# A change to a kernel

A Trainium2 kernel in Tile for eight cores. Each change is traced through the code before it is run; then its result is given, and at the end why.

## The inputs

From the reference program:

~~~python
kernel_name = 'mk_adj_resnorm_d2_adj_r2_051084'
~~~

The reference program's inputs, by name, type and shape, before any split over the cores:

~~~text
x: bfloat16 [128, 128, 512]
adj: bfloat16 [128, 128, 128]
L0_gnn_Wq: bfloat16 [512, 512]
L0_gnn_Wk: bfloat16 [512, 512]
L0_gnn_Wv: bfloat16 [512, 512]
L0_gnn_Wo: bfloat16 [512, 512]
L1_gnn_router_w: bfloat16 [512, 4]
L1_gnn_router_b: bfloat16 [4]
L1_gnn_expert_w: bfloat16 [4, 512, 512]
L1_gnn_bn_gamma: bfloat16 [4, 512]
L1_gnn_bn_beta: bfloat16 [4, 512]
~~~

## The kernel

This version passes the check below.

~~~python
from contextlib import nullcontext
from concourse import mybir
import concourse.bass as bass
from concourse.masks import make_identity
from concourse.libnrt import PhysicalAddress, logical_to_physical_core_id
from concourse.replica_groups import get_dma_mask_from_physical
F32 = mybir.dt.float32
BF = mybir.dt.bfloat16
I32 = mybir.dt.int32
ACT = mybir.ActivationFunctionType
OP = mybir.AluOpType
AX = mybir.AxisListType
NB = 16
G = 4
NH = 16
HD = 32
D = 512
N = 128
PIECES = (1,) * 16
SCALE = D ** -0.5
GROUPS = [list(range(8))]
def input_shard_spec():
    c = ("core_a", "core_b", "hbm")
    return {"x": (c, None, None), "adj": (c, None, None)}
def kernel(tc, ins, outs):
    nc = tc.nc
    x_d, adj_d, out_d = ins["x"], ins["adj"], outs[0]
    with tc.sbuf_pool(name="per", bufs=1) as per:
        x1 = [per.tile([128, D], BF, name=f"x1_{b}") for b in range(NB)]
        ob = [per.tile([128, D], BF, name=f"ob_{b}") for b in range(NB)]
        ident = per.tile([128, 128], BF, name="ident")
        make_identity(nc, ident[:])
        idx_i = per.tile([128, NB], I32, name="idx_i")
        stat_sb = per.tile([128, 37], F32, name="stat_sb")
        flag = per.tile([1, 1], I32, name="flag")
        gam = per.tile([128, 4, 4], BF, name="gam")
        bet = per.tile([128, 4, 4], BF, name="bet")
        gat = per.tile([128, 8, 37], F32, name="gat")
        eps = per.tile([128, 1], F32, name="eps")
        nc.gpsimd.memset(eps[:], 1e-5)
        nc.gpsimd.memset(stat_sb[:], 0.0)
        for safe in (False, True):
            if safe:
                rv = nc.values_load(flag[0:1, 0:1], min_val=0, max_val=1)
            with tc.If(rv != 0) if safe else nullcontext():
                phase1(tc, nc, ins, x1, ob, ident, idx_i, stat_sb, gam, bet, gat, safe)
                phase2(tc, nc, out_d, x1, ob, ident, idx_i, gam, bet, gat, eps, None if safe else flag)
def phase1(tc, nc, ins, x1, ob, ident, idx_i, stat_sb, gam, bet, gat, safe):
    x_d, adj_d = ins["x"], ins["adj"]
    with (
        tc.sbuf_pool(name="c1", bufs=1) as c1,
        tc.sbuf_pool(name="wk", bufs=2) as wk,
        tc.sbuf_pool(name="sm", bufs=4) as sm,
        tc.psum_pool(name="pw", bufs=8) as pw,
    ):
        xs = []
        wn = {}
        wT = {}
        for nm in ("Wq", "Wk", "Wv", "Wo"):
            if safe:
                wn[nm] = c1.tile([128, 4, D], BF, name=f"n{nm}")
            wT[nm] = c1.tile([128, 4, D], BF, name=f"t{nm}")
        ew = c1.tile([128, 4 * 4 * D], BF, name="ew")
        rw = c1.tile([128, 4, 4], BF, name="rw")
        rb = c1.tile([128, 4], BF, name="rb")
        io4 = c1.tile([128, G, 4], F32, name="io4")
        mhalf = c1.tile([128, 1], F32, name="mhalf")
        o128 = c1.tile([128, 1], BF, name="o128")
        ohall = c1.tile([128, NB, 4], BF, name="ohall")
        rbm = c1.tile([128, 4], BF, name="rbm")
        o1 = c1.tile([128, 128], BF, name="o1")
        vt = [c1.tile([128, NH, HD + 1], BF, name=f"v{i}") for i in range(4)]
        adj_all = c1.tile([128, NB, N], BF, name="adj_all") if safe else None
        aT = c1.tile([128, NB, N], BF, name="aT")
        xaT = {}
        def load_x(g):
            t = c1.tile([128, G, D], BF, name=f"x_{g}")
            sl = slice(g * G, g * G + G)
            nc.sync.dma_start(out=t[:], in_=x_d[sl].rearrange("b n d -> n b d"))
            xs.extend(t[:, i, :] for i in range(G))
        def load_small():
            with nc.allow_non_contiguous_dma("small parameter loads"):
                nc.scalar.dma_start(out=rw[:], in_=ins["L1_gnn_router_w"].rearrange("(c p) e -> p c e", p=128))
                nc.scalar.dma_start(out=rb[:], in_=ins["L1_gnn_router_b"][:].partition_broadcast(128))
        def load_expert():
            for e in range(4):
                nc.sync.dma_start(out=ew[:, e * 2048:(e + 1) * 2048].rearrange("p (c k) -> p c k", c=4),
                                  in_=ins["L1_gnn_expert_w"][e].rearrange("(c p) k -> p c k", p=128))
            with nc.allow_non_contiguous_dma("small parameter loads"):
                for e in range(4):
                    nc.sync.dma_start(out=gam[:, e, :], in_=ins["L1_gnn_bn_gamma"][e].rearrange("(c p) -> p c", p=128))
                    nc.sync.dma_start(out=bet[:, e, :], in_=ins["L1_gnn_bn_beta"][e].rearrange("(c p) -> p c", p=128))
        def crossbar_x(g):
            xaT[g] = c1.tile([128, 4, G * N], BF, name=f"xaT{g}")
            nc.sync.dma_start_transpose(out=xaT[g][:], in_=x_d[g * G:g * G + G].rearrange("b n d -> (b n) d"))
        def crossbar_adj(g):
            nc.sync.dma_start_transpose(out=aT[:, g * G:g * G + G, :].rearrange("p b n -> p (b n)"),
                                        in_=adj_d[g * G:g * G + G].rearrange("b n m -> (b n) m"))
        def crossbar_w(nm):
            nc.sync.dma_start_transpose(out=wT[nm][:], in_=ins["L0_gnn_" + nm][:, :])
        load_small()
        if safe:
            for g in range(NB // G):
                load_x(g)
            nc.sync.dma_start(out=adj_all[:], in_=adj_d[:].rearrange("b n m -> n b m"))
            for nm in wn:
                nc.sync.dma_start(out=wn[nm][:], in_=ins["L0_gnn_" + nm].rearrange("(c p) i -> p c i", p=128))
            load_expert()
        else:
            crossbar_x(0)
            for nm in ("Wq", "Wk", "Wv"):
                crossbar_w(nm)
            crossbar_adj(0)
            crossbar_w("Wo")
            crossbar_x(1)
            load_x(0)
            crossbar_adj(1)
            load_x(1)
            for g in (2, 3):
                crossbar_x(g)
                crossbar_adj(g)
            load_x(2)
            load_x(3)
            load_expert()
        nc.gpsimd.memset(mhalf[:], -0.5)
        nc.gpsimd.memset(o128[:], 1.0 / 128)
        for v in vt:
            nc.gpsimd.memset(v[:, :, HD:HD + 1], 1.0)
        for g in range(G):
            for e in range(4):
                nc.gpsimd.memset(io4[:, g, e:e + 1], float(e - 4))
        nc.gpsimd.memset(o1[:], 1.0)
        nc.gpsimd.tensor_scalar(out=rbm[:], in0=rb[:], scalar1=1.0 / 128, scalar2=None, op0=OP.mult)
        def transpose_w(nm, oc):
            pt = pw.tile([128, 4, 128], BF, name="pt", tag="w")
            for ic in range(4):
                nc.tensor.transpose(pt[:, ic, :], wn[nm][:, oc, ic * 128:(ic + 1) * 128], ident[:])
            nc.vector.tensor_copy(wT[nm][:, :, oc * 128:(oc + 1) * 128], pt[:])
        rsall = c1.tile([128, NB, NH], F32, name="rsall")
        E = c1.tile([128, NB, N], BF, name="E")
        qT, kT, pt_, ot_, zT_ = {}, {}, {}, {}, {}
        def xT(b):
            g, i = divmod(b, G)
            if i == 0:
                xaT[g] = wk.tile([128, 4, G * N], BF, name="xaT", bufs=2)
            pt = pw.tile([128, 4, N], BF, name="pt", tag="w")
            for c in range(4):
                nc.tensor.transpose(pt[:, c, :], xs[b][:, c * 128:(c + 1) * 128], ident[:])
            nc.vector.tensor_copy(xaT[g][:, :, i * N:(i + 1) * N], pt[:])
        def adjT(g):
            sl = slice(g * G, g * G + G)
            pt = pw.tile([128, G, N], BF, name="pt", tag="w")
            for i in range(G):
                nc.tensor.transpose(pt[:, i, :], adj_all[:, g * G + i, :], ident[:])
            nc.vector.tensor_copy(aT[:, sl, :], pt[:])
        def expE(g):
            sl = slice(g * G, g * G + G)
            nc.scalar.activation(E[:, sl, :], aT[:, sl, :], ACT.Exp, scale=2.0)
        def qk(g, c, which):
            dst, nm = ((qT, "Wq"), (kT, "Wk"))[which]
            if c == 0:
                dst[g] = wk.tile([128, 4, G * N], BF, name="qT" if which == 0 else "kT")
            pp = pw.tile([128, D], F32, name="pp", tag="w")
            for k in range(4):
                nc.tensor.matmul(pp[:], wT[nm][:, k, c * 128:(c + 1) * 128], xaT[g][:, k, :], start=(k == 0), stop=(k == 3))
            nc.scalar.copy(dst[g][:, c, :], pp[:])
        def vproj(b):
            g, i = divmod(b, G)
            v = vt[b % 4]
            pv = pw.tile([128, D], F32, name="pv", tag="w")
            for k in range(4):
                nc.tensor.matmul(pv[:], xaT[g][:, k, i * N:(i + 1) * N], wT["Wv"][:, k, :], start=(k == 0), stop=(k == 3))
            nc.scalar.copy(v[:, :, 0:HD], pv[:].rearrange("p (h d) -> p h d", h=NH))
        def scores(b):
            g, i = divmod(b, G)
            sl = slice(i * N, (i + 1) * N)
            s4 = [pw.tile([128, 4, N], F32, name=f"s{j}", tag="w") for j in range(4)]
            for c in range(4):
                for j in range(4):
                    pr = slice(32 * j, 32 * j + 32)
                    nc.tensor.matmul(s4[j][:, c, :], kT[g][pr, c, sl], qT[g][pr, c, sl], start=True, stop=True, skip_group_check=True)
            p = pt_[b] = wk.tile([128, NH, N], BF, name="p", bufs=3)
            for j in range(4):
                nc.scalar.activation(p[:, j * 4:j * 4 + 4, :], s4[j][:], ACT.Exp, scale=SCALE)
            for half in range(2):
                hs = slice(half * 8, half * 8 + 8)
                nc.vector.tensor_tensor(out=p[:, hs, :], in0=p[:, hs, :], in1=E[:, b, :].unsqueeze(1).to_broadcast([128, 8, N]), op=OP.mult)
        def pv(b):
            p, v = pt_[b], vt[b % 4]
            ot = ot_[b] = wk.tile([128, NH, HD], BF, name="ot", bufs=3)
            for hf in range(2):
                o = pw.tile([128, 8, HD + 1], F32, name="o", tag="w")
                for q in range(8):
                    h = hf * 8 + q
                    nc.tensor.matmul(o[:, q, :], p[:, (h % 4) * 4 + h // 4, :], v[:, h, :], start=True, stop=True, skip_group_check=True)
                rs = rsall[:, b, hf * 8:hf * 8 + 8].unsqueeze(2)
                nc.vector.reciprocal(rs, o[:, :, HD:HD + 1])
                nc.vector.tensor_tensor(out=ot[:, hf * 8:hf * 8 + 8, :], in0=o[:, :, 0:HD], in1=rs.to_broadcast([128, 8, HD]), op=OP.mult)
        def oTr(b):
            otf = ot_[b][:].rearrange("p h d -> p (h d)")
            po = pw.tile([128, 4, N], BF, name="po", tag="w")
            for c in range(4):
                nc.tensor.transpose(po[:, c, :], otf[:, c * 128:(c + 1) * 128], ident[:])
            oT = ot_[b] = wk.tile([128, 4, N], BF, name="oT")
            nc.vector.tensor_copy(oT[:], po[:])
        def wo_ln(b, act=False, pe_res=False):
            oT = ot_[b]
            pa = pw.tile([128, D], F32, name="pa", tag="w")
            if pe_res:
                nc.tensor.matmul(pa[:], ident[:], xs[b], start=True, stop=False)
            for c in range(4):
                nc.tensor.matmul(pa[:], oT[:, c, :], wT["Wo"][:, c, :], start=(c == 0 and not pe_res), stop=(c == 3))
            if pe_res:
                h_ = pa
            else:
                h_ = wk.tile([128, D], F32, name="h_")
                nc.vector.tensor_tensor(out=h_[:], in0=pa[:], in1=xs[b], op=OP.add)
            bs = sm.tile([128, 6], F32, name="bs")
            nc.vector.bn_stats(bs[:], h_[:])
            mv = sm.tile([128, 2], F32, name="mv")
            nc.vector.bn_aggr(mv[:], bs[:])
            ve = sm.tile([128, 1], F32, name="ve")
            nc.gpsimd.tensor_scalar(out=ve[:], in0=mv[:, 1:2], scalar1=1e-5, scalar2=None, op0=OP.add)
            rstd = sm.tile([128, 1], F32, name="rstd")
            nc.gpsimd.tensor_tensor(out=rstd[:], in0=ve[:], in1=mhalf[:], op=OP.pow)
            if act:
                nm = sm.tile([128, 1], F32, name="nm")
                nc.vector.tensor_scalar(out=nm[:], in0=mv[:, 0:1], scalar1=rstd[:], scalar2=-1.0, op0=OP.mult, op1=OP.mult)
                nc.scalar.activation(x1[b][:], h_[:], ACT.Identity, scale=rstd[:], bias=nm[:])
            else:
                nc.vector.tensor_scalar(out=x1[b][:], in0=h_[:], scalar1=mv[:, 0:1], scalar2=rstd[:], op0=OP.subtract, op1=OP.mult)
        def attn_safe(b):
            g, i = divmod(b, G)
            sl = slice(i * N, (i + 1) * N)
            v = vt[b % 4]
            ot = ot_[b] = wk.tile([128, NH, HD], BF, name="ot", bufs=3)
            a2 = wk.tile([128, N], F32, name="a2", bufs=1)
            nc.vector.tensor_scalar(out=a2[:], in0=adj_all[:, b, :], scalar1=2.0, scalar2=None, op0=OP.mult)
            for j in range(4):
                s4 = pw.tile([128, 4, N], F32, name="s4", tag="w")
                pr = slice(32 * j, 32 * j + 32)
                for c in range(4):
                    nc.tensor.matmul(s4[:, c, :], qT[g][pr, c, sl], kT[g][pr, c, sl], start=True, stop=True, skip_group_check=True)
                lg = wk.tile([128, 4, N], F32, name="lg", bufs=1)
                nc.vector.scalar_tensor_tensor(out=lg[:], in0=s4[:], scalar=SCALE, in1=a2[:].unsqueeze(1).to_broadcast([128, 4, N]),
                                               op0=OP.mult, op1=OP.add)
                mx = sm.tile([128, 4, 1], F32, name="mx_s")
                mn = sm.tile([128, 4, 1], F32, name="mn_s")
                nc.vector.tensor_reduce(out=mx[:], in_=lg[:], axis=AX.X, op=OP.max)
                nc.vector.tensor_reduce(out=mn[:], in_=lg[:], axis=AX.X, op=OP.min)
                nc.vector.tensor_tensor(out=lg[:], in0=lg[:], in1=mx[:].to_broadcast([128, 4, N]), op=OP.subtract)
                nc.vector.tensor_tensor(out=mx[:], in0=mx[:], in1=mn[:], op=OP.subtract)
                nz = sm.tile([128, 4, 1], F32, name="nz_s")
                nc.vector.tensor_scalar(out=nz[:], in0=mn[:], scalar1=0.0, scalar2=None, op0=OP.not_equal)
                nc.vector.tensor_scalar(out=mx[:], in0=mx[:], scalar1=0.0, scalar2=None, op0=OP.not_equal)
                nc.vector.tensor_tensor(out=nz[:], in0=nz[:], in1=mx[:], op=OP.max)
                pe_ = wk.tile([128, 4, N], BF, name="pe_", bufs=1)
                nc.scalar.activation(pe_[:], lg[:], ACT.Exp)
                sr = sm.tile([128, 4, 1], F32, name="sr_s")
                nc.vector.tensor_reduce(out=sr[:], in_=pe_[:], axis=AX.X, op=OP.add)
                nc.vector.reciprocal(sr[:], sr[:])
                nc.vector.tensor_tensor(out=sr[:], in0=sr[:], in1=nz[:], op=OP.mult)
                pT = pw.tile([128, 4, N], BF, name="pT", tag="w")
                for c in range(4):
                    nc.tensor.transpose(pT[:, c, :], pe_[:, c, :], ident[:])
                ps = wk.tile([128, 4, N], BF, name="ps", bufs=1)
                nc.vector.tensor_copy(ps[:], pT[:])
                o = pw.tile([128, 4, HD + 1], F32, name="o_s", tag="w")
                for c in range(4):
                    nc.tensor.matmul(o[:, c, :], ps[:, c, :], v[:, c * 4 + j, :], start=True, stop=True, skip_group_check=True)
                nc.vector.tensor_tensor(out=ot[:].rearrange("p (c j) d -> p j c d", j=4)[:, j], in0=o[:, :, 0:HD], in1=sr[:].to_broadcast([128, 4, HD]), op=OP.mult)
        def guard():
            bad = c1.tile([128, 2, NB * NH], F32, name="bad")
            rf = rsall[:].rearrange("p b h -> p (b h)")
            lo, hi = (1 - 1e-5) / 128, (1 + 1e-5) / 128
            nc.gpsimd.tensor_scalar(out=bad[:, 0, :], in0=rf, scalar1=2.0 ** -100, scalar2=2.0 ** 30, op0=OP.max, op1=OP.min)
            nc.gpsimd.tensor_scalar(out=bad[:, 1, :], in0=rf, scalar1=lo, scalar2=hi, op0=OP.max, op1=OP.min)
            nc.vector.tensor_tensor(out=bad[:, 0, :], in0=bad[:, 0, :], in1=rf, op=OP.not_equal)
            nc.vector.tensor_tensor(out=bad[:, 1, :], in0=bad[:, 1, :], in1=rf, op=OP.is_equal)
            b2 = sm.tile([128, 2], F32, name="b2")
            nc.vector.tensor_reduce(out=b2[:, 0:1], in_=bad[:], axis=AX.XY, op=OP.add)
            nc.vector.tensor_reduce(out=b2[:, 1:2], in_=amx[:], axis=AX.X, op=OP.max)
            nc.vector.tensor_scalar(out=b2[:, 1:2], in0=b2[:, 1:2], scalar1=13.5, scalar2=None, op0=OP.is_gt)
            nc.vector.tensor_tensor(out=b2[:, 0:1], in0=b2[:, 0:1], in1=b2[:, 1:2], op=OP.add)
            pf = pw.tile([1, 1], F32, name="pf", tag="w")
            nc.tensor.matmul(pf[:], b2[:, 0:1], o1f[:, 0:1], start=True, stop=True)
            nc.vector.tensor_copy(stat_sb[0:1, 36:37], pf[:])
        amx = c1.tile([128, NB // G], F32, name="amx")
        o1f = c1.tile([128, 128], F32, name="o1f")
        nc.gpsimd.memset(o1f[:], 1.0)
        def guard_E(g):
            nc.vector.tensor_reduce(out=amx[:, g:g + 1], in_=aT[:, g * G:g * G + G, :].rearrange("p b n -> p (b n)"),
                                    axis=AX.X, op=OP.max, apply_absolute_value=True)
        R = 2
        xh_ = {}
        def rA(b0):
            pr = pw.tile([128, R, 4], F32, name="pr", tag="w")
            for i in range(R):
                for c in range(4):
                    nc.tensor.matmul(pr[:, i, c:c + 1], x1[b0 + i][:, c * 128:(c + 1) * 128], o128[:], start=True, stop=True, skip_group_check=True)
            pd = sm.tile([128, R, 4, 4], F32, name="pd")
            nc.vector.tensor_tensor(out=pd[:], in0=pr[:, :, 0:4].unsqueeze(2).to_broadcast([128, R, 4, 4]),
                                    in1=rw[:].rearrange("p c e -> p e c").unsqueeze(1).to_broadcast([128, R, 4, 4]), op=OP.mult)
            ps = xh_[b0] = sm.tile([128, R, 4], F32, name="ps")
            nc.vector.tensor_reduce(out=ps[:], in_=pd[:], axis=AX.X, op=OP.add)
        def rB(b0):
            pr = pw.tile([128, R, 4], F32, name="ps_", tag="w")
            nc.tensor.matmul(pr[:], o1[:], rbm[:].unsqueeze(1).to_broadcast([128, R, 4]), start=True, stop=False, skip_group_check=True)
            nc.tensor.matmul(pr[:], o1f[:], xh_[b0][:], start=False, stop=True, skip_group_check=True)
            sl = slice(b0, b0 + R)
            mx = sm.tile([128, R, 1], F32, name="mx")
            nc.vector.tensor_reduce(out=mx[:], in_=pr[:], axis=AX.X, op=OP.max)
            eq = sm.tile([128, R, 4], F32, name="eq")
            nc.vector.tensor_tensor(out=eq[:], in0=pr[:], in1=mx[:].to_broadcast([128, R, 4]), op=OP.is_ge)
            nc.vector.tensor_tensor(out=eq[:], in0=eq[:], in1=io4[:, 0:R, :], op=OP.mult)
            am = sm.tile([128, R, 1], F32, name="am")
            nc.vector.tensor_reduce(out=am[:], in_=eq[:], axis=AX.X, op=OP.min)
            nc.vector.tensor_scalar(out=idx_i[:, sl], in0=am[:].rearrange("p g o -> p (g o)"), scalar1=4.0, scalar2=3.0, op0=OP.add, op1=OP.min)
            nc.vector.tensor_tensor(out=ohall[:, sl, :], in0=io4[:, 0:R, :], in1=am[:].to_broadcast([128, R, 4]), op=OP.is_equal)
        def router(b0):
            rA(b0)
            rB(b0)
        def zt(b):
            pz = pw.tile([128, 4, N], F32, name="pz", tag="w")
            for c in range(4):
                nc.tensor.matmul(pz[:, c, :], x1[b][:, c * 128:(c + 1) * 128], aT[:, b, :], start=True, stop=True, skip_group_check=True)
            zT_[b] = wk.tile([128, 4, N], BF, name="zT", bufs=13)
            nc.scalar.copy(zT_[b][:], pz[:])
        def moe(b):
            ev = nc.tensor.value_load(idx_i[0:1, b:b + 1], min_val=0, max_val=3)
            if b == NB - 1:
                sq = sq_[b] = wk.tile([128, D], BF, name="sq", bufs=7)
                for hf in range(2):
                    cs = slice(hf * 256, hf * 256 + 256)
                    pu = pw.tile([128, 256], F32, name="puh", tag="w")
                    for c in range(4):
                        nc.tensor.matmul(pu[:], zT_[b][:, c, :], ew[:, bass.ds(ev * 2048 + c * 512 + hf * 256, 256)], start=(c == 0), stop=(c == 3))
                    nc.vector.tensor_copy(ob[b][:, cs], pu[:])
                    nc.vector.tensor_tensor(out=sq[:, cs], in0=ob[b][:, cs], in1=ob[b][:, cs], op=OP.mult)
                return
            pu = pw.tile([128, D], F32, name="pu", tag="w")
            for c in range(4):
                nc.tensor.matmul(pu[:], zT_[b][:, c, :], ew[:, bass.ds(ev * 2048 + c * 512, 512)], start=(c == 0), stop=(c == 3))
            sq = sq_[b] = wk.tile([128, D], BF, name="sq", bufs=7)
            if b < NB - 3:
                nc.scalar.copy(ob[b][:], pu[:])
            else:
                nc.vector.tensor_copy(ob[b][:], pu[:])
            nc.scalar.activation(sq[:], ob[b][:], ACT.Square)
        sq_ = {}
        def stats(b):
            st = pw.tile([128, 4, 2, 4], F32, name="st", tag="w")
            for q, src in enumerate((ob[b], sq_[b])):
                for c in range(4):
                    nc.tensor.matmul(st[:, c, q, :], src[:, c * 128:(c + 1) * 128], ohall[:, b, :], start=True, stop=True, skip_group_check=True)
            acc = stat_sb[:, 0:32]
            sf = st[:].rearrange("p c t e -> p (c t e)")
            if b == 0:
                nc.vector.tensor_copy(acc, sf)
            else:
                nc.vector.tensor_tensor(out=acc, in0=acc, in1=sf, op=OP.add)
        def finish():
            nc.vector.tensor_reduce(out=stat_sb[:, 32:36], in_=ohall[:].rearrange("p b e -> p e b"), axis=AX.X, op=OP.add)
        def safe_order():
            for nm in ("Wq", "Wk", "Wv", "Wo"):
                for c in range(4):
                    transpose_w(nm, c)
            for g in range(NB // G):
                adjT(g)
                for i in range(G):
                    xT(g * G + i)
                for c in range(4):
                    qk(g, c, 0)
                    qk(g, c, 1)
                for b in range(g * G, g * G + G):
                    vproj(b)
                    attn_safe(b)
                    oTr(b)
                    wo_ln(b)
                    if b % R == R - 1:
                        router(b - R + 1)
                        for a in range(b - R + 1, b + 1):
                            zt(a)
                            moe(a)
                            stats(a)
        wz = c1.tile([128, D], BF, name="wz")
        nc.vector.memset(wz[:], 0.0)
        def warm(n):
            pd = pw.tile([128, D], F32, name="pd", tag="w")
            for _ in range(n):
                nc.tensor.matmul(pd[:], wz[:, 0:128], wz[:], start=True, stop=True, skip_group_check=True)
        def on(f, b, *a):
            if 0 <= b < NB:
                f(b, *a)
        def fast_order():
            warm(14)
            for c in range(4):
                qk(0, c, 0)
            for c in range(4):
                qk(0, c, 1)
            expE(0)
            vproj(0)
            LZ, LM = 3, 12
            for t in range(NB - 1):
                g, i = divmod(t, G)
                scores(t)
                if t < NB - G:
                    qk(g + 1, i, 0)
                on(oTr, t - 2)
                on(pv, t - 1)
                on(vproj, t + 1)
                on(wo_ln, t - 2, True)
                ra = t >= LZ and (t - LZ) % R == R - 1
                if ra:
                    rA(t - LZ - R + 1)
                if t < NB - G:
                    qk(g + 1, i, 1)
                else:
                    moe(t - LM)
                    on(stats, t - LM - 1)
                if i == 2 and g < 3:
                    expE(g + 1)
                on(zt, t - LZ)
                if ra:
                    rB(t - LZ - R + 1)
                if i == 3 or t == 13:
                    guard_E(g)
            scores(15)
            oTr(13)
            pv(14)
            moe(3)
            stats(2)
            zt(12)
            wo_ln(13, True)
            oTr(14)
            moe(4)
            pv(15)
            stats(3)
            wo_ln(14, True, True)
            moe(5)
            oTr(15)
            rA(12)
            zt(13)
            moe(6)
            stats(4)
            wo_ln(15, True, True)
            rB(12)
            for b in range(7, 9):
                moe(b)
                stats(b - 2)
            zt(14)
            guard()
            for b in range(9, 11):
                moe(b)
                stats(b - 2)
            rA(14)
            zt(15)
            moe(11)
            stats(9)
            rB(14)
            for b in range(12, 16):
                moe(b)
                stats(b - 2)
            stats(14)
            stats(15)
            warm(6)
        (safe_order if safe else fast_order)()
        with tc.collective(replica_groups=GROUPS, shared_outs=[gat[:]], sems=1, alternate_barrier_sems=safe) as cc:
            finish()
            inc = cc.remote_dma_broadcast_einops(gat[:], stat_sb[:], remote_sem=cc.sems[0], repeat="R p f -> S p R f")
            cc.wait_inc(cc.sems[0], inc, acquire=[gat[:]])
def phase2(tc, nc, out_d, x1, ob, ident, idx_i, gam, bet, gat, eps, flag):
    with (
        tc.sbuf_pool(name="c2", bufs=1) as c2,
        tc.sbuf_pool(name="land", bufs=1) as lp,
        tc.sbuf_pool(name="w2", bufs=3) as w2,
        tc.psum_pool(name="p2", bufs=1) as p2,
    ):
        land = [lp.tile([128, 7, w, D], BF, name=f"land{j}") for j, w in enumerate(PIECES)]
        evs = [None if b < 2 else nc.vector.value_load(idx_i[0:1, b:b + 1], min_val=0, max_val=3) for b in range(NB)]
        sums = c2.tile([128, 37], F32, name="sums")
        nc.vector.tensor_reduce(out=sums[:], in_=gat[:].rearrange("p r f -> p f r"), axis=AX.X, op=OP.add)
        rc = c2.tile([128, 4], F32, name="rc")
        nc.vector.tensor_scalar(out=rc[:], in0=sums[:, 32:36], scalar1=float(N), scalar2=1.0, op0=OP.mult, op1=OP.max)
        nc.vector.reciprocal(rc[:], rc[:])
        m_ = c2.tile([128, 4, 2, 4], F32, name="m_")
        nc.vector.tensor_tensor(out=m_[:].rearrange("p c t e -> p (c t) e"), in0=sums[:, 0:32].rearrange("p (q e) -> p q e", e=4), in1=rc[:].unsqueeze(1).to_broadcast([128, 8, 4]), op=OP.mult)
        var = c2.tile([128, 4, 4], F32, name="var")
        nc.vector.tensor_tensor(out=var[:], in0=m_[:, :, 0], in1=m_[:, :, 0], op=OP.mult)
        nc.vector.tensor_tensor(out=var[:], in0=m_[:, :, 1], in1=var[:], op=OP.subtract)
        sd = c2.tile([128, 4, 4], F32, name="sd")
        nc.scalar.activation(sd[:], var[:], ACT.Sqrt, bias=eps[:])
        nc.vector.reciprocal(sd[:], sd[:])
        A = c2.tile([128, 4, 4], BF, name="A")
        Bt = c2.tile([128, 4, 4], F32, name="Bt")
        Bb = c2.tile([128, 4, 4], BF, name="Bb")
        nc.vector.tensor_tensor(out=A[:], in0=sd[:], in1=gam[:].rearrange("p e c -> p c e"), op=OP.mult)
        nc.vector.tensor_tensor(out=Bt[:], in0=m_[:, :, 0], in1=A[:], op=OP.mult)
        nc.vector.tensor_tensor(out=Bb[:], in0=bet[:].rearrange("p e c -> p c e"), in1=Bt[:], op=OP.subtract)
        first = []
        for b in range(2):
            ev = nc.tensor.value_load(idx_i[0:1, b:b + 1], min_val=0, max_val=3)
            for src in (A, Bb):
                pt = p2.tile([128, D], F32, name="pt", tag="t", bufs=8)
                for c in range(4):
                    nc.tensor.matmul(pt[:, c * 128:(c + 1) * 128], src[:, c, bass.ds(ev, 1)].to_broadcast([128, 128]), ident[:],
                                     start=True, stop=True, skip_group_check=True)
                first.append(pt)
        if flag is not None:
            nc.vector.tensor_scalar(out=flag[:], in0=sums[0:1, 36:37], scalar1=0.0, scalar2=None, op0=OP.not_equal)
        res = [w2.tile([128, w, D], BF, name=f"res{j}", bufs=1) for j, w in enumerate(PIECES)]
        slot = [(j, i) for j, w in enumerate(PIECES) for i in range(w)]
        def finish_batch(b):
            t = w2.tile([128, D], BF, name="t", bufs=2)
            nc.vector.tensor_tensor(out=t[:], in0=ob[b][:], in1=tabs[0][:, bass.ds(evs[b] * D, D)] if b >= 2 else first[2 * b][:], op=OP.mult)
            nc.vector.tensor_tensor(out=t[:], in0=t[:], in1=tabs[1][:, bass.ds(evs[b] * D, D)] if b >= 2 else first[2 * b + 1][:], op=OP.add)
            r = t
            if b < 2:
                nc.vector.scalar_tensor_tensor(out=r[:], in0=t[:], scalar=0.0, in1=x1[b][:], op0=OP.max, op1=OP.add)
            else:
                y = w2.tile([128, D], BF, name="y")
                nc.scalar.activation(y[:], t[:], ACT.Relu)
                nc.vector.tensor_tensor(out=r[:], in0=y[:], in1=x1[b][:], op=OP.add)
            bs = w2.tile([128, 6], F32, name="bs")
            nc.vector.bn_stats(bs[:], r[:])
            mv = w2.tile([128, 2], F32, name="mv")
            nc.vector.bn_aggr(mv[:], bs[:])
            s2 = w2.tile([128, 1], F32, name="s2")
            nc.scalar.activation(s2[:], mv[:, 1:2], ACT.Sqrt, bias=eps[:])
            nc.vector.reciprocal(s2[:], s2[:])
            j, i = slot[b]
            nc.vector.tensor_scalar(out=res[j][:, i, :], in0=r[:], scalar1=mv[:, 0:1], scalar2=s2[:], op0=OP.subtract, op1=OP.mult)
        tabs = []
        finish_batch(0)
        for q, src in enumerate((A, Bb)):
            tab = c2.tile([128, 4 * D], BF, name=f"tab{q}")
            for e in range(4):
                pt = p2.tile([128, D], F32, name="pt", tag="t", bufs=8)
                for c in range(4):
                    nc.tensor.matmul(pt[:, c * 128:(c + 1) * 128], src[:, c, e:e + 1].to_broadcast([128, 128]), ident[:],
                                     start=True, stop=True, skip_group_check=True)
                nc.scalar.copy(tab[:, e * D:(e + 1) * D], pt[:])
            tabs.append(tab)
        for b in range(1, NB):
            finish_batch(b)
        n_p = len(PIECES)
        with tc.collective(replica_groups=GROUPS, shared_outs=[l[:] for l in land], sems=n_p) as cc:
            for arm in tc.SwitchCoreId([mybir.EngineType.Pool, mybir.EngineType.SP], n=256):
                rank = arm.logical % 8
                base = arm.logical - rank
                if rank == 0:
                    cc.wait_entry_barrier(synchronizes=[l[:] for l in land])
                    b0 = 0
                    for j, w in enumerate(PIECES):
                        tot = 0
                        for r_ in range(1, 8):
                            sp = logical_to_physical_core_id(base + r_, arm.node_id_4)
                            tot += bin(get_dma_mask_from_physical(sp, arm.pa.phys)).count("1")
                        cc.wait_inc(cc.sems[j], tot, acquire=[land[j][:]])
                        nc.sync.dma_start(out=out_d[b0:b0 + w].rearrange("b n d -> n b d"), in_=res[j][:])
                        assert w == 1
                        nc.sync.dma_start(out=out_d[:].rearrange("(r b) n d -> n r b d", b=NB)[:, 1:8, b0, :], in_=land[j][:, :, 0, :])
                        b0 += w
                else:
                    t_ = PhysicalAddress.from_phys(logical_to_physical_core_id(base, arm.node_id_4), arm.node_id_4)
                    mask = get_dma_mask_from_physical(arm.pa.phys, t_.phys)
                    for j in range(n_p):
                        cc.remote_dma(land[j][:, rank - 1], res[j][:], remote_sem=cc.sems[j], pid=t_.pnc,
                                      routing_id=t_.rid, dma_engine_mask=mask)
~~~

## The check

Each version is built for the chip and then run in the instruction-level simulator with its race detector on. The run must end, and the outputs must be finite and agree with the reference within bounds. A version can fail by a data race, a semaphore race, a deadlock, NaN or inf, wrong values, a read of memory that it has not written, or a refusal by the build. The simulator fills memory that was never written with NaN and refuses most reads of bytes that still belong to an earlier tile. Tile gives a tile its slot at its first write; tiles of one tag take their slots in the order in which the code first writes them, while other ready work may be reordered; a deadlock over slots is found when the kernel is built. The race detector takes semaphore waits and drains, with what follows from them, as order. Queue order serves between TensorE's matmuls and transposes, except in the row-tile case below; on another engine it does not order a compute instruction's write after an earlier compute instruction's read, whatever the distance. It also counts as data races, when nothing orders them, two engines on one PSUM bank and 32-partition quadrant, reads included; two matmuls from different row tiles of one tiling mode into one bank and quadrant; and two Pool instructions in which different Q7 cores both read or both write the same 16 partitions, the cores being counted from each operand's start partition. A wait on an engine's compute instruction covers its earlier compute instructions. Most reads of SBUF or PSUM bytes last written under another tensor's name are refused, padding included.

## Change 1, to the kernel above

~~~diff
--- before.py
+++ after.py
@@ -86,10 +86,6 @@
             for e in range(4):
                 nc.sync.dma_start(out=ew[:, e * 2048:(e + 1) * 2048].rearrange("p (c k) -> p c k", c=4),
                                   in_=ins["L1_gnn_expert_w"][e].rearrange("(c p) k -> p c k", p=128))
-            with nc.allow_non_contiguous_dma("small parameter loads"):
-                for e in range(4):
-                    nc.sync.dma_start(out=gam[:, e, :], in_=ins["L1_gnn_bn_gamma"][e].rearrange("(c p) -> p c", p=128))
-                    nc.sync.dma_start(out=bet[:, e, :], in_=ins["L1_gnn_bn_beta"][e].rearrange("(c p) -> p c", p=128))
         def crossbar_x(g):
             xaT[g] = c1.tile([128, 4, G * N], BF, name=f"xaT{g}")
             nc.sync.dma_start_transpose(out=xaT[g][:], in_=x_d[g * G:g * G + G].rearrange("b n d -> (b n) d"))
@@ -119,6 +115,8 @@
             for g in (2, 3):
                 crossbar_x(g)
                 crossbar_adj(g)
+            nc.sync.dma_start_transpose(out=gam[:].rearrange("p e c -> p (e c)"), in_=ins["L1_gnn_bn_gamma"].rearrange("e (c p) -> (e c) p", p=128))
+            nc.sync.dma_start_transpose(out=bet[:].rearrange("p e c -> p (e c)"), in_=ins["L1_gnn_bn_beta"].rearrange("e (c p) -> (e c) p", p=128))
             load_x(2)
             load_x(3)
             load_expert()
@@ -196,8 +194,12 @@
                 rs = rsall[:, b, hf * 8:hf * 8 + 8].unsqueeze(2)
                 nc.vector.reciprocal(rs, o[:, :, HD:HD + 1])
                 nc.vector.tensor_tensor(out=ot[:, hf * 8:hf * 8 + 8, :], in0=o[:, :, 0:HD], in1=rs.to_broadcast([128, 8, HD]), op=OP.mult)
-        def oTr(b):
+        def oTr(b, dma=False):
             otf = ot_[b][:].rearrange("p h d -> p (h d)")
+            if dma:
+                oT = ot_[b] = wk.tile([128, 4, N], BF, name="oT")
+                nc.sync.dma_start_transpose(out=oT[:], in_=otf)
+                return
             po = pw.tile([128, 4, N], BF, name="po", tag="w")
             for c in range(4):
                 nc.tensor.transpose(po[:, c, :], otf[:, c * 128:(c + 1) * 128], ident[:])
@@ -400,14 +402,19 @@
                 qk(0, c, 1)
             expE(0)
             vproj(0)
-            LZ, LM = 3, 12
+            LZ, LM, LX = 3, 12, 11
             for t in range(NB - 1):
                 g, i = divmod(t, G)
                 scores(t)
                 if t < NB - G:
                     qk(g + 1, i, 0)
-                on(oTr, t - 2)
+                if t > LZ and (t - 1 - LZ) % R == R - 1:
+                    rB(t - LZ - R)
+                if t - 2 >= LX:
+                    oTr(t - 2)
                 on(pv, t - 1)
+                if t - 1 < LX:
+                    on(oTr, t - 1, True)
                 on(vproj, t + 1)
                 on(wo_ln, t - 2, True)
                 ra = t >= LZ and (t - LZ) % R == R - 1
@@ -421,13 +428,12 @@
                 if i == 2 and g < 3:
                     expE(g + 1)
                 on(zt, t - LZ)
-                if ra:
-                    rB(t - LZ - R + 1)
                 if i == 3 or t == 13:
                     guard_E(g)
             scores(15)
             oTr(13)
             pv(14)
+            rB(10)
             moe(3)
             stats(2)
             zt(12)
~~~

### Trace

1. Hunks in the diff's order.
 - Hunk 1 deletes the eight small loads of `gam` and `bet` from `load_expert`, which both passes call.
 - Hunk 2 adds, in the fast branch only, two SP crossbar transposes into `gam` and `bet`, between the last `crossbar_adj` and `load_x(2)`.
 - Hunk 3 gives `oTr` a `dma` form: it takes an `oT` tile (pool `wk`, tag "oT", two slots) and fills it by an SP transpose from `otf`, with no PSUM tile.
 - Hunk 4 adds `LX = 11`, moves the router's second half `rB` to the next iteration, and splits `oTr` between `t - 1` (DMA) and `t - 2` (TensorE).
 - Hunk 5 removes the old `rB` call from the end of the iteration.
 - The same hunk's last line adds `rB(10)` after `pv(14)`. `idx_i`, `ohall`, `xh_`, and PSUM tag "w" are touched.

2. Who writes `gam` and `bet` in the safe pass? The loop `for safe in (False, True)` runs the fast phase first, unconditionally. Both tiles are in `per`, with one slot and their own names, and nothing else writes them. The safe `phase2` therefore reads what the fast transposes left. The safe branch calls `load_expert`, which now loads only `ew`. No byte is unwritten: 128 partitions by 16 elements is the whole tile.

3. Are values and shapes right? `ins["L1_gnn_bn_gamma"].rearrange("e (c p) -> (e c) p", p=128)` has e = 4, c = 4. Strides are 512 for e and 128 for c, so they merge into 16 rows of 128. The output is `gam[:].rearrange("p e c -> p (e c)")`, shape [128, 16]. Column e*4+c at partition p receives gamma[e, c*128+p]. The deleted load put the same element at `gam[p, e, c]`. `bet` is identical.

4. Is the transpose legal at that size? The Trainium skill's DMA page asks for HWDGE, an SBUF destination, a 2-byte dtype, a partition dimension that is a multiple of 16, and 32-byte alignment. SP is HWDGE. The removed SP loads copied into BF tiles without a cast, so the source is bf16. The input has 16 rows and 128 columns, exactly one crossbar tile. Each `gam` partition is 32 bytes, and SBUF tiles are padded in units of 32 bytes per partition, so the start is aligned although `stat_sb` is 148 bytes and `flag` is 4.

5. `oTr(b, True)`: which layout results? The source `otf` is [128, 512] bf16, rows n and columns d. The destination is `oT[:]`, [128, 4, 128]. The unchanged `crossbar_w` writes [128, 4, 512] from [512, 512], and its consumers read `wT[nm][:, k, ...]` as block k of the input columns. By that convention oT[p, c, n] = otf[n, c*128+p]. The old TensorE form transposed `otf[:, c * 128:(c + 1) * 128]` into `po[:, c, :]`, the same block. `wo_ln` reads `oT[:, c, :]` as the stationary operand against `wT["Wo"][:, c, :]`, so it receives the expected rows.

6. May the source be in SBUF? The page's constraint names only the destination's memory, and its text mentions SBUF-to-SBUF crossbar transposes. The partition dimension is 128 and a row is 1024 bytes contiguous. No printed rule is broken; the builder's own check of an SBUF source is not printed, which leaves a residue of doubt.

7. Is each batch transposed exactly once, before `wo_ln`?
 - t=0: `on(oTr, -1, True)` does nothing.
 - t=1: `pv(0)`, then `oTr(0, True)`; `wo_ln(-1)` is skipped.
 - t=2: `pv(1)`, `oTr(1, True)`, `wo_ln(0)`.
 - t=11: `t - 2` is 9, so no TensorE form; `pv(10)`, `oTr(10, True)`, `wo_ln(9)`.
 - t=12: 10 >= 11 is false and 11 < 11 is false, so no transpose; `wo_ln(10)` uses the tile made at t=11.
 - t=13: `oTr(11)` by TensorE, `pv(12)`, `wo_ln(11)`.
 - t=14: `oTr(12)`, `pv(13)`, `wo_ln(12)`. The tail does 13, 14, 15.
 Every batch from 0 to 15 occurs once, after its own `pv`.

8. Do the slots hold? Tag "oT" has two. At t=5, `oTr(4)` takes the slot of batch 2, whose last reader `wo_ln(2)` stood at t=4. Batch 3 occupies the other until `wo_ln(3)`, later at t=5, and that does not wait on batch 4. `oTr(11)` at t=13 takes batch 9's slot, read at t=11. Tag "ot" has three slots: `pv(4)` takes batch 1's, whose DMA reader was issued at t=2. No release waits on a later first write. In the DMA form the name `ot_[b]` is rebound after `otf` was taken, so the source is still the old tile.

9. Could two transpose streams overlap? All transposes, old and new, come from `nc.sync`; ACT issues only the plain `rw` and `rb` loads, and there is no transposing gather. That is one stream. Order against `pv`'s VectorE writes and TensorE's reads of `oT` is by Tile's semaphores, since both operands are tracked tiles.

10. Can the SP queue block itself? Its earlier entries write single-slot `c1` and `per` tiles that nothing held before. An `oTr` transpose at the head waits for `pv(b)`, which needs `vproj` and `scores`, fed by the crossbar loads placed before it. `load_x` and `load_expert` precede it in the code and wait on no compute. No cycle closes.

11. Transposes against remote writes: the last DMA transpose, batch 10, is consumed by `wo_ln(10)`, and its `x1` leads to `stats(10)`, hence to `stat_sb`, which this core sends. `gam` and `bet` have no such chain, but Tile serializes transposes against remote-DMA sends, and they are issued near the start.

12. Router arithmetic. `rA` runs at t=4,6,...,14 with b0 = 0,2,...,10. The new condition `(t - 1 - LZ) % R == R - 1` holds at t=5,7,9,11,13, giving `rB(t - 5)` = 0,2,4,6,8. `rB(10)` follows the loop, after `rA(10)` at t=14. The tail's `rA(12)`/`rB(12)` and `rA(14)`/`rB(14)` stay. Each `xh_[b0]` is written before it is read; tag "ps" in `sm` has four slots, and at most two are live.

13. Does any consumer now precede its index? `moe(0)` at t=12 reads `idx_i` column 0, written at t=5. `moe(9)` in the tail needs `rB(8)` from t=13. `moe(10)` and `stats(10)` come after `rB(10)`. `finish` reads `ohall` at the end. None is early.

14. PSUM: `rB`'s tile takes one of eight "w" slots, now between `scores(t)` and `pv(t-1)`. Its inputs are `rbm`, `o1`, `o1f`, and an `xh_` computed an iteration earlier, so its readers finish without any later tile. The DMA form takes no bank. Both matmuls into `pr` are one accumulation group in a bank of its own.

15. Weighing: every consumer of moved or newly produced data has a traced producer, and no fault was found. The riskiest new access is `nc.sync.dma_start_transpose(out=oT[:], in_=otf)`; its layout is closed by `wo_ln`'s `oT[:, c, :]`, and its slot by `wo_ln(t - 3)` standing before `oTr(t - 1)`. The remaining risk is a builder refusal of the SBUF source or of the 16-row transpose. The forecast is a pass.

Verdict before the run: it passes the check (chance of passing: 78 in 100).

### Result

The version passed the check.

## Why change 1 passed

A near version read memory that it had not written, or went out of bounds:

~~~text
concourse.bass_interp.WorkerFailure: Worker process crashed during simulation: 1 (exit code 1), 2 (exit code 1), 3 (exit code 1), 4 (exit code 1), 5 (exit code 1), 6 (exit code 1), 7 (exit code 1), 8 (exit code 1)
Worker 1 raised RuntimeError: Attempt to read data for sbuf tensor idx_i_134 (id: 39) accessed memory that's uninitialized
(The other workers' errors are in this exception's `raised`, and on stderr.)
~~~

From that version to this one:

~~~diff
--- before.py
+++ after.py
@@ -434,4 +434,5 @@
             oTr(13)
             pv(14)
+            rB(10)
             moe(3)
             stats(2)
~~~

The place where it could most easily have broken is the router's moved second half. `rB` is the only writer of `idx_i` and `ohall`. In the loop it now runs one iteration after its `rA`, at t = 5, 7, 9, 11 and 13, for b0 = 0, 2, 4, 6 and 8. The last loop `rA`, at t = 14, prepares b0 = 10, and no later loop trip finishes it. The added tail line `rB(10)` does, writing columns 10 and 11 before `moe(10)` loads `idx_i[0:1, b:b + 1]`, and before `stats(10)` and `finish` read `ohall`.

The near version lacks only that line. Its columns 10 and 11 are never written in the fast pass, and its message reports an uninitialized read of `idx_i`. The reader is likely the TensorE `value_load` in `moe(10)`; the message names the tensor, not the instruction. The rule is the check's: a version can fail by a read of memory that it has not written, and a load of `idx_i` is such a read here.

The moved attention transposes keep their own order: each `oTr(t - 1, True)` stands after `pv(t - 1)`, and `wo_ln(t - 2)` reads the tile one iteration later. Batches 11 and 12 take `oTr(t - 2)` at t = 13 and 14, so batches 0 to 12 are each transposed once in the loop.

The trace in hindsight. The forecast was right. Steps 12 and 13 decided it: they list `rB` for 0, 2, 4, 6, 8 in the loop, put `rB(10)` after the `rA(10)` of t = 14, and place `moe(10)` and `stats(10)` behind it. Step 15 ranked the `oT` transpose as riskiest, while the near run broke on the router index. Step 1 is false in "The same hunk's last line adds `rB(10)`": `moe(3)`, `stats(2)` and `zt(12)` follow it there. Step 6 rested on a builder check that is not printed; the pass settles that the build accepts the SBUF source, and likewise the 16-row transposes of step 4. It does not settle the chip.

To carry over. When the second half of a paired step is delayed by one loop iteration, list its indices by hand and check that the tail runs the one the loop no longer reaches, before the first reader of its output.
